# A change to a kernel

A Trainium2 kernel in raw Bass. Each change is traced through the code before it is run; then its result is given, and at the end why.

## The inputs

From the reference program:

~~~python
kernel_name = 'mk_decoder_preln_d1_seqx_r4_0e5453'
~~~

The reference program's inputs, by name, type and shape:

~~~text
x: float32 [8, 512, 256]
ctx_1024: float32 [8, 512, 256]
L0_attn_W_A: float32 [16, 256]
L0_attn_W_V: float32 [256, 256]
L0_attn_W_O: float32 [256, 256]
L0_attn_b_O: float32 [256]
L0_xattn_WK: float32 [256, 256]
L0_xattn_WV: float32 [256, 256]
L0_xattn_WQ: float32 [256, 256]
L0_ffn_router_w: float32 [256, 16]
L0_ffn_wg_r: float32 [16, 256, 64]
L0_ffn_wu_r: float32 [16, 256, 64]
L0_ffn_wd_r: float32 [16, 64, 256]
L0_ffn_wg_s: float32 [2, 256, 128]
L0_ffn_wu_s: float32 [2, 256, 128]
L0_ffn_wd_s: float32 [2, 128, 256]
~~~

## The kernel

This version passes the check below. Parts that the changes do not touch are left out, as marked.

~~~python
from contextlib import ExitStack
import concourse.bass as bass
from concourse import mybir
P = 128
ALU = mybir.AluOpType
ACT = mybir.ActivationFunctionType
AX = mybir.AxisListType
F32 = mybir.dt.float32
F16 = mybir.dt.float16
BF16 = mybir.dt.bfloat16
U32 = mybir.dt.uint32
I32 = mybir.dt.int32
B, S, E = 8, 512, 256
H, D = 16, 16
NE, MR = 16, 64
C = S // P
K2 = E // P
NSH = 2
PAIRS = NE * MR // P
MID = NSH + PAIRS
PAD = P
ZROW = PAD + S
EPS = 1e-5
NEG = -1e30
SLOTS = 3
X_H = 256.0
X_W = 64.0
X_Z = 4096.0
X_V = 16.0
X_MIX = 64.0
X_QK = 1024.0
X_Q = 256.0
X_VX = 16.0
X_P = 4096.0
X_MID = 16.0
TURNED = ["mix.0", "mix.1", "combT", "h2.0", "h2.1", "pt0", "pt1", "p0", "pt2", "p1", "pt3", "p2", "p3", "h3.0", "h3.1",
          "h1.0", "h1.1", "none"]
SCORE = ["z", "g0", "g1", "g2", "s0", "s1", "g3", "s2", "g4", "s3", "g5", "g6", "g7", "g8", "g9", "none"]
ROWS = ["logit", "v0", "v2", "u0", "o0", "o2", "u1", "u2", "u3", "u4", "u5", "u6", "u7", "u8", "u9", "none"]
AHEAD = 3
CONTEXT_AT = {4: (3, (0, 1)), 5: (3, (2, 3)), 6: (4, (0, 1)), 7: (4, (2, 3)), 8: (5, (0, 1, 2, 3))}
SAME_PAIR = {5: 2, 6: 4, 7: 6}
CONTEXT_IN = {2: 6, 3: 7}
UNITS = 4
class Signal:
    def __init__(self, sem, per_round, before=0):
        self.sem, self.per_round, self.before = sem, per_round, before
    def at(self, n, count):
        return n * self.per_round + (count + self.before)
class Banks:
    def __init__(self, order, banks, ready, taken):
        assert len(order) % 2 == 0
        self.order, self.banks = order, banks
        self.reached = {}
        n = len(order)
        self.ready, self.taken = Signal(ready, n, n), Signal(taken, n, n)
    def bank(self, use):
        return self.banks[self.order.index(use) % 2]
    def is_ready(self, it, use):
        return self.ready.at(it, self.order.index(use) + 1)
    def was_ready(self, it, use):
        return self.ready.at(it, self.order.index(use) + 1 - len(self.order))
    def is_taken(self, it, use):
        return self.taken.at(it, self.order.index(use) + 1)
    def is_free(self, it, use):
        return self.taken.at(it, self.order.index(use) - 1)
    def reach(self, eng, signal, it, use=None):
        key = (id(eng), signal is self.ready)
        at = self.reached.get(key, 0)
        to = len(self.order) if use is None else self.order.index(use)
        if to > at:
            eng.wait_ge(signal.sem, signal.at(it, at))
            eng.sem_inc(signal.sem, to - at)
        self.reached[key] = 0 if use is None else to + 1
    def fill(self, pe, it, use):
        self.reach(pe, self.ready, it, use)
        pe.wait_ge(self.taken.sem, self.is_free(it, use))
    def take(self, dve, it, use):
        self.reach(dve, self.taken, it, use)
    def begin(self, eng, signal, use):
        eng.sem_inc(signal.sem, self.order.index(use))
        self.reached[(id(eng), signal is self.ready)] = self.order.index(use)
def three_passes(pe, out, stationary, moving, start, stop, **kw):
    pe.matmul(out, stationary[0], moving[0], start=start, stop=False, **kw)
    pe.matmul(out, stationary[0], moving[1], start=False, stop=False, **kw)
    return pe.matmul(out, stationary[1], moving[0], start=False, stop=stop, **kw)
def decoder_layer(nc, x, xr, ctxT, wa, wv, wo, bo, wq, wk, wvx, rw, gu_s, wd_s, gu_r, wd_r, out):
    with ExitStack() as ctx:
        def sb(name, shape, dt=F32):
            return ctx.enter_context(nc.sbuf_tensor(name, shape, dt))
        def bank(name, shape=(P, 512), dt=F32):
            return ctx.enter_context(nc.psum_tensor(name, list(shape), dt))
        def sem(name):
            return ctx.enter_context(nc.semaphore(name))
        def sig(name, per_batch, before=0):
            return Signal(sem(name), per_batch, before)
# ... lines 97 to 106 left out
        NS, NR = 2 * NSH * P, 2 * PAIRS * P
# ... lines 108 to 131 left out
        mixT_by_k = sb("mixT", [P, K2, 2, S], F16)
        mixT = mixT_by_k[:].rearrange("p k a s -> p a k s")
        vx = sb("vx", [P, 2, C, E], F16)
        qT = sb("qT", [P, 2, K2, S], F16)
# ... lines 136 to 144 left out
        probT = sb("probT", [P, 2, 2, S], F16)
        h3 = sb("h3", [P, C, E])
        x_out = sb("x_out", [P, C, E])
        h3T = sb("h3T", [P, 2, K2, S], F16)
# ... lines 149 to 185 left out
        EARLY, MIDDLE = names.index("wk") + 1, names.index("rw")
        pieces = [(n, slice(None), slice(None)) for n in range(names.index("gu_r"))]
        pieces += [(names.index("gu_r"), slice(k, k + 1), slice(at, at + NR // 2))
                   for k in range(K2) for at in range(0, NR, NR // 2)]
        pieces += [(names.index("wd_r"), slice(at, at + PAIRS // 2), slice(None)) for at in range(0, PAIRS, PAIRS // 2)]
        borrowed = {"gu_s": (x_out, 0), "wd_s": (h3, 0), "wo": (h3, 2), "wvx": (x_res, 0)}
        stage = sb("stage", [P, sum(k * n for name, _, _, k, n in loads if name not in borrowed)])
        staged, at = {}, 0
        for name, _, _, k, n in loads:
            if name in borrowed:
                buffer, c = borrowed[name]
                flat = buffer[:, c:c + k * n // E].rearrange("p c e -> p (c e)")
            else:
                flat = stage[:, at:at + k * n]
                at += k * n
            staged[name] = flat.rearrange("p (k n) -> p k n", k=k)
        comb_rows = stage[:, 0:PAIRS * S].rearrange("p (q s) -> p q s", q=PAIRS)
        cT_ins = 4 * [cT_in[:], mid[:].rearrange("p a j s -> p (a j s)").bitcast(F32)[:, 0:K2 * S]
                  .rearrange("p (k s) -> p k s", k=K2)]
        cT_ins[7] = cT_in[:]
        cTs = [cT[:], w_q_k[:].rearrange("p w a k e -> p (w a k e)").rearrange("p (a k s) -> p a k s", a=2, k=K2)]
        pairs = [(qT[:], vx[:]),
                 (mixT_by_k[:].rearrange("p k a s -> p (k a s)").rearrange("p (a k s) -> p a k s", a=2, k=K2),
                  probT[:].rearrange("p a n (k e) -> p a (n k) e", e=E))]
        for n in range(3):
            q_v = [stage[:, 1024 * (2 * n + i):1024 * (2 * n + i + 1)].bitcast(F16) for i in range(2)]
            pairs.append((q_v[0].rearrange("p (a k s) -> p a k s", a=2, k=K2),
                          q_v[1].rearrange("p (a c e) -> p a c e", a=2, c=C)))
        pairs += [pairs[2], pairs[4], pairs[4]]
        turned = Banks(TURNED, [bank(f"turned{k}") for k in range(2)], sem("turned_ready"), sem("turned_taken"))
        score = Banks(SCORE, [bank(f"score{k}") for k in range(2)], sem("score_ready"), sem("score_taken"))
        rows = Banks(ROWS, [bank(f"rows{k}") for k in range(2)], sem("rows_ready"), sem("rows_taken"))
        wide = bank("wide", [P, 2, 512])
        comb_dram = nc.dram_tensor("comb_scratch", [NE, S], F32, kind="Internal").ap()
        q_dram = nc.dram_tensor("q_scratch", [B, P, 2 * K2 * S], F16, kind="Internal").ap()
        v_dram = nc.dram_tensor("v_scratch", [B, P, 2 * C * E], F16, kind="Internal").ap()
        z_dram = nc.dram_tensor("z_scratch", [B, 2 * H, ZROW], F16, kind="Internal").ap()
# ... lines 223 to 234 left out
        c_loaded = [sem(f"c_loaded{n}") for n in range(B)]
        ctx_stored = [sem(f"ctx_stored{n}") for n in range(B)]
        ctx_loaded = sig("ctx_loaded", 32)
        z_stored = sig("z_stored", 16)
# ... lines 239 to 247 left out
        c_split = sig("c_split", K2)
        ctx_ready = sig("ctx_ready", UNITS)
        ctx_hi = sig("ctx_hi", UNITS)
        ctx_taken = sig("ctx_taken", UNITS)
# ... lines 252 to 264 left out
        mix_taken = sem("mix_taken")
# ... lines 266 to 290 left out
        def hold(eng, signal, value):
            eng.wait_ge(signal.sem, value)
            eng.sem_inc(held[eng.engine], 1)
        def backwards(row):
            return row.rearrange("p (c t) -> p c t", t=P)[:, :, ::-1]
        def parts(t, *index):
            return [t[(slice(None), a, *index)] for a in range(2)]
# ... lines 298 to 309 left out
        def context_unit(n, u, half):
            if u < K2:
                return pairs[n][0][:, half, u], X_Q / X_QK
            return (pairs[n][1][:, half, 2 * (u - K2):2 * (u - K2) + 2].rearrange("p c e -> p (c e)"), X_VX / X_W)
        block = ctx.enter_context(nc.Block())
        @block.sync
        def _(sp):
            def load_x(b, turned_in=None):
                if turned_in is not None:
                    sp.wait_ge(turned.ready.sem, turned.is_ready(turned_in, "h1.1"))
                elif not isinstance(b, int) or b > 0:
                    sp.wait_ge(h1p_split.sem, h1p_split.at(b - 4, 1))
                sp.dma_start(x_in[:], xr[b].rearrange("(c p) e -> p c e", p=P)).then_inc(x_loaded.sem, 16)
            def load_residual(b):
                if not isinstance(b, int) or b > 0:
                    sp.wait_ge(rows.taken.sem, rows.is_taken(b, "o2"))
                sp.dma_start(x_bo[:], x[b].rearrange("(c p) e -> p c e", p=P)).then_inc(xb_loaded.sem, 16)
            def move_mix(b):
                for g in range(K2):
                    hold(sp, mix_split, mix_split.at(b - 1, g + 1))
                    sp.dma_start(mixT_by_k[:, g].rearrange("p a (c s) -> p (a c) s", s=P),
                                 mix[:, g].rearrange("p a c e -> p (a c e)"), transpose=True).then_inc(mixT_moved[g].sem, 16)
            def move_h1(b):
                sp.wait_ge(rows.ready.sem, rows.is_ready(b - 1, "v2"))
                hold(sp, h1p_split, h1p_split.at(b - 3, 1))
                sp.dma_start(h1T[:].rearrange("p a k (c s) -> p (a k c) s", s=P),
                             h1p[:].rearrange("p a k c e -> p (a k c e)"), transpose=True).then_inc(h1T_moved.sem, 16)
            def load_context(n):
                if n >= 2:
                    sp.wait_ge(c_split.sem, c_split.at(n - 2 if n < B - 1 else n - 1, K2))
                sp.dma_start(cT_ins[n], ctxT[n].rearrange("(k p) s -> p k s", p=P)).then_inc(c_loaded[n], 16)
            def store_context(n):
                sp.wait_ge(ctx_taken.sem, ctx_taken.at(n, UNITS))
                for dram, buf, inner in ((q_dram, pairs[n][0], "p a k s -> p (a k s)"),
                                         (v_dram, pairs[n][1], "p a c e -> p (a c e)")):
                    sp.dma_start(dram[n], buf.rearrange(inner)).then_inc(ctx_stored[n], 16)
            def fetch_context(it, b):
                if isinstance(b, int):
                    sp.wait_ge(ctx_stored[b], 32)
                sp.wait_ge(turned.ready.sem, turned.is_ready(it, "p3"))
                sp.dma_start(qT[:].rearrange("p a k s -> p (a k s)"), q_dram[b]).then_inc(ctx_loaded.sem, 16)
                sp.dma_start(vx[:].rearrange("p a c e -> p (a c e)"), v_dram[b]).then_inc(ctx_loaded.sem, 16)
            load_x(0)
            for n, (name, src, _, _, _) in enumerate(loads):
# ... lines 354 to 363 left out
            def iteration(it, f, m, d, n, c=None):
# ... lines 365 to 373 left out
                    sp.wait_ge(comb_stored.sem, comb_stored.at(it - 2, 16))
                    for at in range(0, PAIRS, PAIRS // 2):
                        for g in range(2):
                            rows_of = bass.AP(comb_dram.tensor, comb_dram.offset + (2 * at + g) * S,
                                              [[0, MR], [2 * S, PAIRS // 2], [1, S]])
                            sp.dma_start(comb_rows[MR * g:MR * g + MR, at:at + PAIRS // 2], rows_of)\
                                .then_inc(comb_loaded[2 * at // PAIRS].sem, 16)
                if d and n:
                    load_x(it + 1, 1 if c == 6 else None)
                if f and d:
                    load_residual(it)
                if f and m and not d:
                    load_context(4)
                    load_context(5)
                if f:
                    sp.wait_ge(z_stored.sem, z_stored.at(it, 16))
                    if not m:
                        sp.wait_ge(pads_stored, 16)
                    if m:
                        sp.wait_ge(mix_ready.sem, mix_ready.at(it - 1, 2))
                    for a in range(2):
                        src = z_dram[it, a * H:(a + 1) * H, PAD - P + 1:ZROW]
                        skewed = bass.AP(src.tensor, src.offset, [[1, P], [ZROW, H], [1, S]])
                        sp.dma_start(toep[:, a], skewed).then_inc(toep_loaded.sem, 16)
                if f and not d:
                    load_residual(it)
                if f and not m:
                    load_context(2)
                    load_context(3)
                    store_context(1)
                if n and m and not d:
                    load_x(it + 1, 0)
                if f and m and not d:
                    store_context(2)
                    store_context(3)
                    load_context(6)
                    store_context(4)
                    store_context(5)
                if c is not None:
                    store_context(c)
                    if c + 1 < B:
                        load_context(c + 1)
# ... lines 416 to 423 left out
            iteration(1, True, True, False, True)
            sp.wait_ge(w_lo, len(pieces))
            iterations(sp, iteration, 2)
            sp.wait_ge(y_stored.sem, y_stored.at(B, 0))
        @block.gpsimd
        def _(pool):
# ... lines 430 to 444 left out
            def reciprocal_deviation(b, n):
                hold(pool, aggr_done[n], aggr_done[n].at(b, 1))
                pool.tensor_scalar(var_eps[n][:], mean_var[n][:, :, 1], EPS, X_H ** -2, ALU.add,
                                   ALU.mult).then_inc(eps_added[n].sem, 1)
                pool.wait_ge(eps_added[n].sem, eps_added[n].at(b, 1))
                pool.tensor_tensor(rstd[n][:], var_eps[n][:], minus_half[:], ALU.pow).then_inc(rstd_done[n].sem, 1)
            def part_mid(b, j):
                pool.wait_ge(mid_hi.sem, mid_hi.at(b, j + 1))
                pool.tensor_tensor(mid[:, 1, j % SLOTS], gated[:, j % SLOTS], mid[:, 0, j % SLOTS],
                                   ALU.subtract).then_inc(mid_split.sem, 1)
            def add_bias(b):
                pool.wait_ge(bo_loaded, 16)
                pool.wait_ge(xb_loaded.sem, xb_loaded.at(b, 16))
                for c in range(C):
                    last = pool.tensor_tensor(x_bo[:, c], x_bo[:, c], b_o[:], ALU.add)
                last.then_inc(x_biased.sem, 1)
            def part_context_columns(n):
                for k in range(K2):
                    pool.wait_ge(c_hi.sem, c_hi.at(n, k + 1))
                    pool.tensor_tensor(cTs[n % 2][:, 1, k], cT_ins[n][:, k], cTs[n % 2][:, 0, k],
                                       ALU.subtract).then_inc(c_split.sem, 1)
# ... lines 466 to 494 left out
        def _(act):
            act.sem_inc(y_stored.sem, 16)
            def part_weights(some):
                for i in some:
                    n, k, at = pieces[i]
                    name, _, dst, _, _ = loads[n]
                    act.wait_ge(w_loaded[n], 16)
                    act.activation(dst[:, 0, k, at], staged[name][:, k, at], ACT.Copy, scale=X_W).then_inc(w_hi, 1)
            def part_product():
                for k in range(K2):
                    act.wait_ge(qk_product, k + 1)
                    act.activation(w_qk[:, 0, k], wide[:, k, 0:E], ACT.Copy,
                                   scale=X_QK / (X_W * X_W * 16)).then_inc(qk_hi, 1)
            def part_turned(it, b, dst, hi, use):
                for k in range(K2):
                    act.wait_ge(turned.ready.sem, turned.is_ready(it, f"{use}.{k}"))
                    act.activation(dst[:, 0, k], turned.bank(f"{use}.{k}")[:], ACT.Copy).then_inc(hi.sem, 1)
            def part_h1(b):
                act.wait_ge(h_ready[0].sem, h_ready[0].at(b, 2))
                if not isinstance(b, int) or b > 3:
                    act.wait_ge(h1T_moved.sem, h1T_moved.at(b - 4, 16))
                act.activation(h1p[:, 0].rearrange("p k c e -> p c k e"), x_in[:].rearrange("p c (k e) -> p c k e", k=K2),
                               ACT.Copy).then_inc(h1p_hi.sem, 1)
            def take_first_mix(g):
                act.wait_ge(mix_ready.sem, mix_ready.at(0, g + 1))
                act.activation(h2[:, :, P * g:P * g + P], wide[:, g].rearrange("p (c e) -> p c e", c=C), ACT.Copy,
                               scale=X_MIX / (X_Z * X_V)).then_inc(mix_taken, 1)
            def take_mix(b, g):
                act.wait_ge(mix_ready.sem, mix_ready.at(b, g + 1))
                act.activation(mix[:, g, 0].rearrange("p c e -> p (c e)"), wide[:, g], ACT.Copy,
                               scale=X_MIX / (X_Z * X_V)).then_inc(mix_hi.sem, 1)
            def part_values(it, b, c):
                act.wait_ge(rows.ready.sem, rows.is_ready(it, f"v{c}"))
                act.activation(val[:, 0, c:c + 2].rearrange("p c e -> p (c e)"), rows.bank(f"v{c}")[:], ACT.Copy,
                               scale=X_V / (X_H * X_W)).then_inc(val_hi.sem, 1)
            def part_context_columns(n):
                act.wait_ge(c_loaded[n], 16)
                if n >= 2:
                    act.wait_ge(ctx_ready.sem, ctx_ready.at(n - 2, UNITS))
                for k in range(K2):
                    act.activation(cTs[n % 2][:, 0, k], cT_ins[n][:, k], ACT.Copy).then_inc(c_hi.sem, 1)
            def part_context(n, units):
                if n in SAME_PAIR and 0 in units:
                    act.wait_ge(ctx_stored[SAME_PAIR[n]], 32)
                for u in units:
                    act.wait_ge(ctx_ready.sem, ctx_ready.at(n, u + 1))
                    dst, scale = context_unit(n, u, 0)
                    act.activation(dst, wide[:, u % 2], ACT.Copy, scale=scale).then_inc(ctx_hi.sem, 1)
            def exp_scores(it, b, c):
                act.wait_ge(score_maxed.sem, score_maxed.at(b, c + 1))
                n = P * (c + 1)
                act.activation(prob[:, c % 2, 0:n], score.bank(f"s{c}")[:, 0:n], ACT.Exp, bias=s_bias[:, c:c + 1],
                               scale=1 / (X_Q * X_H), accum_out=s_sum[:, c:c + 1]).then_inc(prob_ready.sem, 1)
            def part_prob(it, b, c):
                act.wait_ge(turned.ready.sem, turned.is_ready(it, f"pt{c}"))
                n = P * (c + 1)
                act.activation(probT[:, 0, c % 2, 0:n], turned.bank(f"pt{c}")[:, 0:n], ACT.Copy,
                               scale=X_P).then_inc(probT_hi.sem, 1)
            def tanh(it, b, j):
                act.wait_ge(mid_split.sem, mid_split.at(b, j + 1 - SLOTS))
                act.wait_ge(score.ready.sem, score.is_ready(it, f"g{j}"))
                act.activation(gated[:, j % SLOTS], score.bank(f"g{j}")[:], ACT.Tanh,
                               scale=0.5 / (X_H * X_W)).then_inc(tanh_done.sem, 1)
            def part_mid(b, j):
                act.wait_ge(gated_done.sem, gated_done.at(b, j + 1))
                act.activation(mid[:, 0, j % SLOTS], gated[:, j % SLOTS], ACT.Copy).then_inc(mid_hi.sem, 1)
            def part_z(b):
                if not isinstance(b, int) or b > 0:
                    act.wait_ge(z_stored.sem, z_stored.at(b, 0))
                act.wait_ge(score.taken.sem, score.is_taken(b, "z"))
                act.activation(z_parts[:, 0], z_exp[:], ACT.Copy, scale=z_rsum[:]).then_inc(z_hi.sem, 1)
            def keep_x(b):
                act.wait_ge(h_ready[2].sem, h_ready[2].at(b, 2))
                act.wait_ge(y_stored.sem, y_stored.at(b, 0))
                act.activation(x_out[:], x_res[:], ACT.Copy).then_inc(x_kept.sem, 1)
            def z_powers(b):
                act.wait_ge(z_maxed.sem, z_maxed.at(b, 2))
                act.activation(z_exp[:], backwards(score.bank("z")[0:H, :]), ACT.Exp, bias=z_bias[:],
                               scale=D ** -0.5 / (X_H * X_W), accum_out=z_sum[:]).then_inc(z_exped.sem, 1)
            def iteration(it, f, m, d, n, c=None):
                first = f and m and not d
                if first:
                    part_context(1, (0, 1))
                    part_weights(range(10, 12))
                    part_context(1, (2, 3))
                    part_weights(range(12, len(pieces)))
                if f and d and c != 6:
                    part_z(it)
                if d:
                    act.wait_ge(shifted.sem, shifted.at(it - 2, 2))
                    act.activation(e2[:], e2_in[:], ACT.Exp).then_inc(l_exped.sem, 1)
                    act.activation(l_exp[:], l_shift[:], ACT.Exp).then_inc(l_exped.sem, 1)
                if f and (not d or c == 6):
                    z_powers(it)
                    part_z(it)
                if first:
                    part_context_columns(2)
                    part_context_columns(3)
                for g in range(K2):
                    if first:
                        take_first_mix(g)
                    elif m:
                        take_mix(it - 1, g)
                if f:
                    part_values(it, it, 0)
                if first:
                    act.wait_ge(ctx_stored[1], 32)
                    part_turned(it, it - 1, mixT, mixT_hi, "mix")
                if f:
                    part_values(it, it, 2)
                if f and not m:
                    part_context(0, (0, 1))
                    part_context_columns(1)
                    part_context(0, (2, 3))
                    part_weights(range(MIDDLE, 10))
                if d:
                    keep_x(it - 2)
                if c is not None:
                    part_context_columns(c)
                for j in range(AHEAD):
                    if c is not None and j == 1:
                        part_context(c, range(UNITS))
                    if d:
                        if j:
                            part_mid(it - 2, j - 1)
                        tanh(it, it - 2, j)
                if first:
                    act.wait_ge(w_lo, len(pieces))
                    part_context(2, range(UNITS))
                if m:
                    part_turned(it, it - 1, h2T, h2T_hi, "h2")
                    exp_scores(it, it - 1, 0)
                    exp_scores(it, it - 1, 1)
                for j in range(AHEAD, MID):
                    if d and j < MID - 1:
                        part_mid(it - 2, j - 1)
                    if d:
                        tanh(it, it - 2, j)
                    if d and j == MID - 1:
                        part_mid(it - 2, j - 1)
                    if m and j < C + AHEAD:
                        part_prob(it, it - 1, j - AHEAD)
                        if j - 1 < C:
                            exp_scores(it, it - 1, j - 1)
                    if n and d and j == 6:
                        part_h1(it + 1)
                    if first and j == AHEAD:
                        part_context_columns(4)
                    if first and j in CONTEXT_AT:
                        k, units = CONTEXT_AT[j]
                        part_context(k, units)
                        if (k, units[-1]) == (3, UNITS - 1):
                            part_context_columns(5)
                if m:
                    part_turned(it, it - 1, h3T, h3T_hi, "h3")
                if d:
                    part_mid(it - 2, MID - 1)
                if n and d:
                    z_powers(it + 1)
                elif n:
                    part_turned(it, it + 1, h1T, h1T_hi, "h1")
            part_weights(range(EARLY))
            part_turned(-1, 0, h1T, h1T_hi, "h1")
            part_product()
            part_weights(range(EARLY, MIDDLE))
            part_context_columns(0)
            iteration(0, True, False, False, True)
            iterations(act, iteration)
        @block.vector
        def _(dve):
            turned.begin(dve, turned.taken, "h1.0")
            for banks in (score, rows):
                dve.sem_inc(banks.taken.sem, len(banks.order))
            for n in range(3):
                dve.sem_inc(h_ready[n].sem, 1)
            dve.sem_inc(y_taken.sem, 4)
            def part_weights(some):
                for i in some:
                    n, k, at = pieces[i]
                    name, _, dst, _, _ = loads[n]
                    dve.wait_ge(w_hi, i + 1)
                    dve.scalar_tensor_tensor(dst[:, 1, k, at], staged[name][:, k, at], X_W, dst[:, 0, k, at],
                                             ALU.mult, ALU.subtract).then_inc(w_lo, 1)
            def part_product():
                for k in range(K2):
                    dve.wait_ge(qk_hi, k + 1)
                    dve.scalar_tensor_tensor(w_qk[:, 1, k], wide[:, k, 0:E], X_QK / (X_W * X_W * 16), w_qk[:, 0, k],
                                             ALU.mult, ALU.subtract).then_inc(qk_lo, 1)
            def statistics(n, src, blocks):
                for c in blocks:
                    last = dve.bn_stats(stats[n][:, c], src[:, c])
                return last
            def aggregate(b, n, last):
                last.then_inc(stats_done[n].sem, 1)
                hold(dve, stats_done[n], stats_done[n].at(b, 1))
                for c in range(C):
                    last = dve.bn_aggr(mean_var[n][:, c], stats[n][:, c])
                last.then_inc(aggr_done[n].sem, 1)
            def normalise(b, it, n, src, dst):
                if n:
                    dve.wait_ge(turned.ready.sem, turned.was_ready(it, f"h{n + 1}.1"))
                dve.wait_ge(rstd_done[n].sem, rstd_done[n].at(b, 1))
                for c in range(C):
                    last = dve.tensor_scalar(dst[:, c], src[:, c], mean_var[n][:, c, 0:1], rstd[n][:, c:c + 1],
                                             ALU.subtract, ALU.mult)
                    if c % 2:
                        last.then_inc(h_ready[n].sem, 1)
            def part_turned(it, b, dst, hi, use):
                for k in range(K2):
                    turned.take(dve, it, f"{use}.{k}")
                    dve.wait_ge(hi.sem, hi.at(b, k + 1))
                    dve.tensor_tensor(dst[:, 1, k], turned.bank(f"{use}.{k}")[:], dst[:, 0, k],
                                      ALU.subtract).then_inc(turned.taken.sem, 1)
            def part_h1(b):
                dve.wait_ge(h1p_hi.sem, h1p_hi.at(b - 3, 1))
                hi, lo = (h1p[:, a].rearrange("p k c e -> p c k e") for a in range(2))
                dve.tensor_tensor(lo, x_in[:].rearrange("p c (k e) -> p c k e", k=K2), hi,
                                  ALU.subtract).then_inc(h1p_split.sem, 1)
            def part_mix(b, g):
                dve.wait_ge(mix_hi.sem, mix_hi.at(b - 1, g + 1))
                hi, lo = (mix[:, g, a].rearrange("p c e -> p (c e)") for a in range(2))
                dve.scalar_tensor_tensor(lo, wide[:, g], X_MIX / (X_Z * X_V), hi, ALU.mult,
                                         ALU.subtract).then_inc(mix_split.sem, 1)
            def z_max(b):
                score.take(dve, b, "z")
                dve.wait_ge(score.ready.sem, score.is_ready(b, "z"))
                dve.reduce_max(z_nmax[:], score.bank("z")[0:H, :], AX.X, negate=True).then_inc(z_maxed.sem, 1)
                dve.wait_ge(z_maxed.sem, z_maxed.at(b, 1))
                dve.tensor_scalar(z_bias[:], z_nmax[:], D ** -0.5 / (X_H * X_W), None,
                                  ALU.mult).then_inc(z_maxed.sem, 1)
            def part_values(it, b, c):
                rows.take(dve, it, f"v{c}")
                dve.wait_ge(val_hi.sem, val_hi.at(b, c // 2 + 1))
                dve.scalar_tensor_tensor(val[:, 1, c:c + 2].rearrange("p c e -> p (c e)"), rows.bank(f"v{c}")[:],
                                         X_V / (X_H * X_W), val[:, 0, c:c + 2].rearrange("p c e -> p (c e)"),
                                         ALU.mult, ALU.subtract).then_inc(rows.taken.sem, 1)
            def part_context(n, units):
                for u in units:
                    dve.wait_ge(ctx_hi.sem, ctx_hi.at(n, u + 1))
                    hi, scale = context_unit(n, u, 0)
                    lo, _ = context_unit(n, u, 1)
                    dve.scalar_tensor_tensor(lo, wide[:, u % 2], scale, hi, ALU.mult,
                                             ALU.subtract).then_inc(ctx_taken.sem, 1)
            def score_max(it, b, c):
                score.take(dve, it, f"s{c}")
                dve.wait_ge(score.ready.sem, score.is_ready(it, f"s{c}"))
                dve.reduce_max(s_nmax[:, c:c + 1], score.bank(f"s{c}")[:, 0:P * (c + 1)], AX.X,
                               negate=True).then_inc(row_max.sem, 1)
                dve.wait_ge(row_max.sem, row_max.at(b, c + 1))
                dve.tensor_scalar(s_bias[:, c:c + 1], s_nmax[:, c:c + 1], 1 / (X_Q * X_H), None,
                                  ALU.mult).then_inc(score_maxed.sem, 1)
            def score_sum(it, b, c):
                dve.wait_ge(prob_ready.sem, prob_ready.at(b, c + 1))
                dve.tensor_scalar(s_scaled[:, c:c + 1], s_sum[:, c:c + 1], X_P * X_VX, None,
                                  ALU.mult).then_inc(prob_scaled.sem, 1)
                dve.wait_ge(prob_scaled.sem, prob_scaled.at(b, c + 1))
                dve.reciprocal(s_rsum[:, c:c + 1], s_scaled[:, c:c + 1]).then_inc(score.taken.sem, 1)
            def part_prob(it, b, c):
                turned.take(dve, it, f"pt{c}")
                dve.wait_ge(probT_hi.sem, probT_hi.at(b, c + 1))
                n = P * (c + 1)
                dve.scalar_tensor_tensor(probT[:, 1, c % 2, 0:n], turned.bank(f"pt{c}")[:, 0:n], X_P,
                                         probT[:, 0, c % 2, 0:n], ALU.mult, ALU.subtract).then_inc(turned.taken.sem, 1)
            def attended(it, c):
                turned.take(dve, it, f"p{c}")
                dve.wait_ge(score.taken.sem, score.is_taken(it, f"s{c}"))
                dve.wait_ge(turned.ready.sem, turned.is_ready(it, f"p{c}"))
                dve.scalar_tensor_tensor(x_res[:, c], turned.bank(f"p{c}")[:, 0:E], s_rsum[:, c:c + 1], x_res[:, c],
                                         ALU.mult, ALU.add).then_inc(turned.taken.sem, 1)
# ... lines 764 to 784 left out
            def gate(it, b, j):
                open_gate(it, b, j)
                pass_gate(it, b, j)
            def route(it, b):
                rows.take(dve, it, "logit")
                dve.wait_ge(rows.ready.sem, rows.is_ready(it, "logit"))
                dve.tensor_scalar(logit[:], rows.bank("logit")[:, 0:C * NE].rearrange("p (c e) -> p c e", c=C),
                                  1 / (X_H * X_W), None, ALU.mult).then_inc(rows.taken.sem, 1)
                hold(dve, rows.taken, rows.is_taken(it, "logit"))
                for c in range(C):
                    last = dve.max(top[:, c], logit[:, c])
                last.then_inc(topped.sem, 1)
                hold(dve, topped, topped.at(b, 1))
                for c in range(C):
                    last = dve.max_index(top_i[:, c], top[:, c], logit[:, c])
                last.then_inc(top_found.sem, 1)
                dve.tensor_tensor(e2_in[:], top[:, :, 1], top[:, :, 0], ALU.subtract).then_inc(shifted.sem, 1)
                dve.tensor_tensor(l_shift[:], logit[:], top[:, :, 0:1].to_broadcast([P, C, NE]),
                                  ALU.subtract).then_inc(shifted.sem, 1)
                dve.wait_ge(top_found.sem, top_found.at(b, 1))
                dve.tensor_copy(top_f[:], top_i[:, :, 0:2]).then_inc(weighed.sem, 1)
            def z_invert(b):
                dve.wait_ge(z_exped.sem, z_exped.at(b, 1))
                dve.tensor_scalar(z_scaled[:], z_sum[:], 1 / X_Z, None, ALU.mult).then_inc(z_summed.sem, 1)
                dve.wait_ge(z_summed.sem, z_summed.at(b, 1))
                dve.reciprocal(z_rsum[:], z_scaled[:]).then_inc(score.taken.sem, 1)
            def part_z(b):
                dve.wait_ge(z_hi.sem, z_hi.at(b, 1))
                dve.scalar_tensor_tensor(z_parts[:, 1], z_exp[:], z_rsum[:], z_parts[:, 0], ALU.mult,
                                         ALU.subtract).then_inc(z_split.sem, 1)
# ... lines 815 to 834 left out
            def take_comb(it):
                turned.take(dve, it, "combT")
                dve.wait_ge(turned.ready.sem, turned.is_ready(it, "combT"))
                dve.tensor_copy(combT[:], turned.bank("combT")[0:NE, :]).then_inc(turned.taken.sem, 1)
            def x_statistics(b, blocks=range(C)):
                if 0 in blocks:
                    dve.wait_ge(x_loaded.sem, x_loaded.at(b, 16))
                last = statistics(0, x_in, blocks)
                if C - 1 in blocks:
                    aggregate(b, 0, last)
            def iteration(it, f, m, d, n, c=None):
                first = f and m and not d
                if first:
                    part_context(1, (0, 1))
                    part_weights(range(10, 12))
                    part_context(1, (2, 3))
                    part_weights(range(12, len(pieces)))
                if f and d and c != 6:
                    z_invert(it)
                if d:
                    turned.take(dve, it, "combT")
                    route(it, it - 2)
                if f and (not d or c == 6):
                    z_max(it)
                    z_invert(it)
                if f:
                    part_z(it)
                if d and not m:
                    score.take(dve, it, "g0")
                    rows.take(dve, it, "u0")
                    gate(it, it - 2, 0)
                    score.take(dve, it, "g1")
                    rows.take(dve, it, "u1")
                if d:
                    weigh(it - 2)
                if d and m:
                    part_mix(it - 1, 0)
                if d:
                    combine(it - 2)
                if d and m:
                    part_mix(it - 1, 1)
                if f:
                    part_values(it, it, 0)
                if first:
                    part_turned(it, it - 1, mixT, mixT_hi, "mix")
                if f:
                    part_values(it, it, 2)
                if f and not m:
                    part_context(0, (0, 1))
                    x_statistics(1)
                    part_context(0, (2, 3))
                    normalise(1, 0, 0, x_in, x_in)
                    part_weights(range(MIDDLE, 10))
                if d:
                    take_comb(it)
                if d and m:
                    gate(it, it - 2, 0)
                if m:
                    dve.wait_ge(x_biased.sem, x_biased.at(it - 1, 1))
                    dve.wait_ge(x_kept.sem, x_kept.at(it - 2, 1))
# ... lines 895 to 904 left out
                if c is not None:
                    part_context(c, range(UNITS))
                if d:
                    gate(it, it - 2, 1)
                if first:
                    part_context(2, (0, 1))
                if m:
                    normalise(it - 1, it, 1, x_res, h2)
                if first:
                    part_context(2, (2, 3))
                if d:
                    open_gate(it, it - 2, 2)
# ... lines 917 to 990 left out
        def _(pe):
# ... lines 992 to 995 left out
            def turn(it, use, src):
                for k in range(K2):
                    turned.fill(pe, it, f"{use}.{k}")
                    for c in range(C):
                        last = pe.transpose(turned.bank(f"{use}.{k}")[:, P * c:P * c + P], src[:, c, P * k:P * k + P],
                                            ident[:])
                    last.then_inc(turned.ready.sem, 1)
# ... lines 1003 to 1014 left out
            def project(it, use, src, w):
                rows.fill(pe, it, use)
                for c in range(2):
                    at = P * (int(use[-1]) + c)
                    for k in range(K2):
                        last = three_passes(pe, rows.bank(use)[:, E * c:E * c + E], parts(src, k, slice(at, at + P)),
                                            parts(w, k, slice(None)), start=(k == 0), stop=(k == K2 - 1))
                last.then_inc(rows.ready.sem, 1)
            def project_mix(it, first):
                for use in ("o0", "o2"):
                    rows.fill(pe, it, use)
# ... lines 1026 to 1035 left out
                    last.then_inc(rows.ready.sem, 1)
            def context(n, units):
                if 0 in units:
                    pe.wait_ge(c_split.sem, c_split.at(n, K2))
                for u in units:
                    if ctx_taken.at(n, u - 1) > 0:
                        pe.wait_ge(ctx_taken.sem, ctx_taken.at(n, u - 1))
                    for c in range(2):
                        for k in range(K2):
                            if u < K2:
                                if c:
                                    continue
                                last = three_passes(pe, wide[:, u], parts(w_qk, k, slice(P * u, P * u + P)),
                                                    parts(cTs[n % 2], k, slice(None)), start=(k == 0),
                                                    stop=(k == K2 - 1))
                            else:
                                at = P * (2 * (u - K2) + c)
                                last = three_passes(pe, wide[:, u % 2, E * c:E * c + E],
                                                    parts(cTs[n % 2], k, slice(at, at + P)),
                                                    parts(w_vx, k, slice(None)), start=(k == 0), stop=(k == K2 - 1))
                    last.then_inc(ctx_ready.sem, 1)
# ... lines 1057 to 1065 left out
            def z_product(b):
                score.fill(pe, b, "z")
                for k in range(K2):
                    last = three_passes(pe, score.bank("z")[0:H, :], parts(w_a, k, slice(None)),
                                        parts(h1T, k, slice(None)), start=(k == 0), stop=(k == K2 - 1))
                last.then_inc(score.ready.sem, 1)
            def toeplitz(it, b, g):
                if g == 0:
                    pe.wait_ge(toep_loaded.sem, toep_loaded.at(b, 32))
                    pe.wait_ge(rows.taken.sem, rows.is_taken(it - 1, "v2"))
                pe.wait_ge(y_taken.sem, y_taken.at(b, g - 3))
                for n in range(H // 2):
                    head = H // 2 * g + n
                    acc = wide[:, g].rearrange("p (c h d) -> p c h d", c=C, d=D)[:, :, n]
                    for delta in range(C):
                        last = three_passes(pe, acc[:, delta:C, :], parts(toep, head, slice(P * delta, P * delta + P)),
                                            parts(val, slice(0, C - delta), slice(D * head, D * head + D)),
                                            start=(delta == 0), stop=(delta == C - 1), skip_group_check=True)
                last.then_inc(mix_ready.sem, 1)
# ... lines 1085 to 1093 left out
            def turn_probs(it, b, c):
                turned.fill(pe, it, f"pt{c}")
                pe.wait_ge(prob_ready.sem, prob_ready.at(b, c + 1))
                for t in range(c + 1):
                    last = pe.transpose(turned.bank(f"pt{c}")[:, P * t:P * t + P], prob[:, c % 2, P * t:P * t + P],
                                        ident[:])
                last.then_inc(turned.ready.sem, 1)
            def attend(it, c):
                turned.fill(pe, it, f"p{c}")
                pe.wait_ge(turned.taken.sem, turned.is_taken(it, f"pt{c}"))
                for t in range(c + 1):
                    last = three_passes(pe, turned.bank(f"p{c}")[:, 0:E], parts(probT, c % 2, slice(P * t, P * t + P)),
                                        parts(vx, t, slice(None)), start=(t == 0), stop=(t == c))
                last.then_inc(turned.ready.sem, 1)
            def gate_up(it, j):
                halves = ((0, score, f"g{j}"), (P, rows, f"u{j}"))
                for at, banks, use in halves[::-1] if j == AHEAD else halves:
                    banks.fill(pe, it, use)
                    for k in range(K2):
                        last = three_passes(pe, banks.bank(use)[:],
                                            parts(w_gu, k, slice(2 * P * j + at, 2 * P * j + at + P)),
                                            parts(h3T, k, slice(None)), start=(k == 0), stop=(k == K2 - 1))
                    last.then_inc(banks.ready.sem, 1)
            def turn_comb(it):
                turned.fill(pe, it, "combT")
                pe.wait_ge(weighed.sem, weighed.at(it - 2, 8))
                for c in range(C):
                    last = pe.transpose(turned.bank("combT")[0:NE, P * c:P * c + P], comb[:, c], ident[:])
                last.then_inc(turned.ready.sem, 1)
            def down(b, j):
                pe.wait_ge(mid_split.sem, mid_split.at(b, j + 1))
                for c in range(C):
                    last = three_passes(pe, wide[:, c // 2, E * (c % 2):E * (c % 2) + E],
                                        parts(mid, j % SLOTS, slice(P * c, P * c + P)), parts(w_d, j, slice(None)),
                                        start=(j == 0 and c % 2 == 0), stop=(j == MID - 1), skip_group_check=True)
                if j == MID - 1:
                    last.then_inc(y_ready.sem, 1)
            def iteration(it, f, m, d, n, c=None):
                first = f and m and not d
                if d and (not f or c == 6):
                    logits(it)
                if f and (not d or c == 6):
                    pe.wait_ge(turned.taken.sem, turned.is_taken(it - 1, "h1.1"))
                    z_product(it)
                if f and d:
                    project(it, "v0", h1T, w_v)
                if m:
                    pe.wait_ge(ctx_taken.sem, ctx_taken.at(1 if first else 5 if c == 6 else 6 if c == 7 else B - 1, UNITS))
                    toeplitz(it, it - 1, 0)
                    toeplitz(it, it - 1, 1)
                if f:
                    project(it, "v2" if d else "v0", h1T, w_v)
                if first:
                    pe.wait_ge(mix_taken, K2)
                    turn(it, "mix", h2)
                if f and not d:
                    project(it, "v2", h1T, w_v)
                if f and not m:
                    context(0, range(UNITS))
                if d and m:
                    turn_comb(it)
                if d:
                    gate_up(it, 0)
                if m:
                    project_mix(it, first)
                if c is not None:
                    context(c, range(UNITS))
                if d:
                    gate_up(it, 1)
# ... lines 1163 to 1166 left out
                if d and m:
                    if c is not None:
                        pe.wait_ge(ctx_taken.sem, ctx_taken.at(c, UNITS))
                    down(it - 2, 0)
                if d:
                    gate_up(it, 2)
                if d and not m:
                    down(it - 2, 1)
                if first:
                    context(2, range(UNITS))
                if m:
                    turn_halves(it, "h2", h2, h_ready[1], it - 1)
                if d and m:
                    down(it - 2, 1)
                if m:
                    pe.wait_ge(ctx_loaded.sem, ctx_loaded.at(it - 1, 0))
                    if first:
                        pe.wait_ge(ctx_taken.sem, ctx_taken.at(0, UNITS))
                    pe.wait_ge(turned.taken.sem, turned.is_taken(it, "h2.1"))
                    scores(it, 0)
                    scores(it, 1)
                for j in range(AHEAD, MID):
                    if d:
                        gate_up(it, j)
                    if m:
                        at = j - AHEAD
                        if at < C:
                            turn_probs(it, it - 1, at)
# ... lines 1195 to 1198 left out
                        if not d and 0 <= at - 1 < C:
                            attend(it, at - 1)
                    if first and j in CONTEXT_AT:
                        context(*CONTEXT_AT[j])
                    if d and m and j <= C:
                        down(it - 2, j - 1)
                    if d and (C + 1 if m else AHEAD) < j < MID - 1:
                        down(it - 2, j - 2)
                if d and not m:
# ... lines 1208 to 1216 left out
                elif n:
                    pe.wait_ge(h_ready[0].sem, h_ready[0].at(it + 1, 2))
                    turn(it, "h1", x_in)
                if d:
                    down(it - 2, MID - 2)
                if n and d:
                    turned.reach(pe, turned.ready, it)
                    rows.reach(pe, rows.ready, it)
                    logits(it + 1)
                if d:
                    down(it - 2, MID - 1)
                if f and not m:
                    context(1, range(UNITS))
                if not (n and d):
                    for banks in (turned, rows, score):
                        banks.reach(pe, banks.ready, it)
            pe.wait_ge(h_ready[0].sem, h_ready[0].at(0, 2))
            turn(-1, "h1", x_in)
            turned.reach(pe, turned.ready, -1)
            pe.wait_ge(w_lo, EARLY)
            for n in range(K2):
                for k in range(K2):
                    last = three_passes(pe, wide[:, n, 0:E], parts(w_q, k, slice(P * n, P * n + P)),
                                        parts(w_k, k, slice(None)), start=(k == 0), stop=(k == K2 - 1))
                last.then_inc(qk_product, 1)
# ... lines 1242 to 1244 left out
            iteration(1, True, True, False, True)
            pe.wait_ge(w_lo, len(pieces))
            for it, c in CONTEXT_IN.items():
                iteration(it, True, True, True, True, c)
            with pe.Fori(2 + len(CONTEXT_IN), B - 1) as it:
                iteration(it, True, True, True, True)
            iteration(B - 1, True, True, True, False)
            iteration(B, False, True, True, False)
            iteration(B + 1, False, False, True, False)
def kernel(x, ctx_1024, L0_attn_W_A, L0_attn_W_V, L0_attn_W_O, L0_attn_b_O, L0_xattn_WK, L0_xattn_WV,
# ... lines 1255 to 1259 left out
    def gate_up_columns(g, u):
        n, d, m = g.shape
        g, u = (np.transpose(np.asarray(w), (1, 0, 2)).reshape(d, n * m // P, 1, P) for w in (g, u))
        return np.ascontiguousarray(np.concatenate([g, u], axis=2).reshape(d, 2 * n * m))
# ... lines 1264 to 1281 left out
    args = [nc.dram_tensor(f"in_{n}", a.shape, mybir.dt.from_np(a.dtype), kind="ExternalInput").ap()
            for n, a in arrays.items()]
    out = nc.dram_tensor("out_0", (B, S, E), F32, kind="ExternalOutput").ap()
# ... lines 1285 to 1288 left out
~~~

## The check

Each version is built for the chip and then run in the instruction-level simulator with its race detector on. The run must end, and the outputs must be finite and agree with the reference within bounds. A version can fail by a data race, a semaphore race, a deadlock, NaN or inf, wrong values, a read of memory that it has not written, or a refusal by the build. The simulator fills memory that was never written with NaN and refuses most reads of bytes that still belong to an earlier tile.

## Change 1, to the kernel above

~~~diff
--- before.py
+++ after.py
@@ -204,9 +204,7 @@
                   .rearrange("p (k s) -> p k s", k=K2)]
         cT_ins[7] = cT_in[:]
         cTs = [cT[:], w_q_k[:].rearrange("p w a k e -> p (w a k e)").rearrange("p (a k s) -> p a k s", a=2, k=K2)]
-        pairs = [(qT[:], vx[:]),
-                 (mixT_by_k[:].rearrange("p k a s -> p (k a s)").rearrange("p (a k s) -> p a k s", a=2, k=K2),
-                  probT[:].rearrange("p a n (k e) -> p a (n k) e", e=E))]
+        pairs = [(qT[:], vx[:]), (h3T[:], probT[:].rearrange("p a n (k e) -> p a (n k) e", e=E))]
         for n in range(3):
             q_v = [stage[:, 1024 * (2 * n + i):1024 * (2 * n + i + 1)].bitcast(F16) for i in range(2)]
             pairs.append((q_v[0].rearrange("p (a k s) -> p a k s", a=2, k=K2),
@@ -383,6 +381,7 @@
                 if f and d:
                     load_residual(it)
                 if f and m and not d:
+                    store_context(1)
                     load_context(4)
                     load_context(5)
                 if f:
@@ -400,7 +399,6 @@
                 if f and not m:
                     load_context(2)
                     load_context(3)
-                    store_context(1)
                 if n and m and not d:
                     load_x(it + 1, 0)
                 if f and m and not d:
@@ -576,8 +574,6 @@
                 if first:
                     part_context(1, (0, 1))
                     part_weights(range(10, 12))
-                    part_context(1, (2, 3))
-                    part_weights(range(12, len(pieces)))
                 if f and d and c != 6:
                     part_z(it)
                 if d:
@@ -587,21 +583,22 @@
                 if f and (not d or c == 6):
                     z_powers(it)
                     part_z(it)
-                if first:
-                    part_context_columns(2)
-                    part_context_columns(3)
                 for g in range(K2):
                     if first:
+                        part_context_columns(2 + g)
                         take_first_mix(g)
                     elif m:
                         take_mix(it - 1, g)
                 if f:
                     part_values(it, it, 0)
                 if first:
-                    act.wait_ge(ctx_stored[1], 32)
+                    part_context(1, (2,))
                     part_turned(it, it - 1, mixT, mixT_hi, "mix")
+                    part_context(1, (3,))
                 if f:
                     part_values(it, it, 2)
+                if first:
+                    part_weights(range(12, len(pieces)))
                 if f and not m:
                     part_context(0, (0, 1))
                     part_context_columns(1)
@@ -632,6 +629,8 @@
                         tanh(it, it - 2, j)
                     if d and j == MID - 1:
                         part_mid(it - 2, j - 1)
+                    if first and j == AHEAD:
+                        act.wait_ge(ctx_stored[1], 32)
                     if m and j < C + AHEAD:
                         part_prob(it, it - 1, j - AHEAD)
                         if j - 1 < C:
@@ -847,8 +846,6 @@
                 if first:
                     part_context(1, (0, 1))
                     part_weights(range(10, 12))
-                    part_context(1, (2, 3))
-                    part_weights(range(12, len(pieces)))
                 if f and d and c != 6:
                     z_invert(it)
                 if d:
@@ -876,9 +873,13 @@
                 if f:
                     part_values(it, it, 0)
                 if first:
+                    part_context(1, (2,))
                     part_turned(it, it - 1, mixT, mixT_hi, "mix")
+                    part_context(1, (3,))
                 if f:
                     part_values(it, it, 2)
+                if first:
+                    part_weights(range(12, len(pieces)))
                 if f and not m:
                     part_context(0, (0, 1))
                     x_statistics(1)
@@ -1138,14 +1139,20 @@
                 if f and d:
                     project(it, "v0", h1T, w_v)
                 if m:
-                    pe.wait_ge(ctx_taken.sem, ctx_taken.at(1 if first else 5 if c == 6 else 6 if c == 7 else B - 1, UNITS))
+                    if first:
+                        pe.wait_ge(ctx_taken.sem, ctx_taken.at(1, 2))
+                    else:
+                        pe.wait_ge(ctx_taken.sem, ctx_taken.at(5 if c == 6 else 6 if c == 7 else B - 1, UNITS))
                     toeplitz(it, it - 1, 0)
                     toeplitz(it, it - 1, 1)
                 if f:
                     project(it, "v2" if d else "v0", h1T, w_v)
                 if first:
+                    pe.wait_ge(mix_taken, 1)
+                    context(1, (2,))
                     pe.wait_ge(mix_taken, K2)
                     turn(it, "mix", h2)
+                    context(1, (3,))
                 if f and not d:
                     project(it, "v2", h1T, w_v)
                 if f and not m:
@@ -1226,7 +1233,7 @@
                 if d:
                     down(it - 2, MID - 1)
                 if f and not m:
-                    context(1, range(UNITS))
+                    context(1, (0, 1))
                 if not (n and d):
                     for banks in (turned, rows, score):
                         banks.reach(pe, banks.ready, it)
~~~

### Trace

1. The hunks in order.
 - `pairs[1]`: the q part of context 1 moves from the `mixT_by_k` storage to `h3T[:]`; the v part stays on `probT`.
 - SP, iteration 1: `store_context(1)` now comes before `load_context(4)`. Its old place, after `load_context(3)` in iteration 0, is removed.
 - ACT, first: `part_context(1, (2, 3))` and `part_weights(range(12, ...))` leave the head.
 - ACT: `part_context_columns(2)` and `(3)` move into the `g` loop as `part_context_columns(2 + g)`, ahead of `take_first_mix(g)`.
 - ACT: the wait on `ctx_stored[1]` leaves the mix turn. Units 2 and 3 are taken around `part_turned(... "mix")`, and the weights follow `part_values(it, it, 2)`.
 - ACT: `act.wait_ge(ctx_stored[1], 32)` is added at `j == AHEAD`.
 - DVE: the same move of units 2, 3 and the weights.
 - PE: before the toeplitz products, the first iteration waits only for `ctx_taken.at(1, 2)`. `context(1, (2,))` follows `mix_taken` 1, and `context(1, (3,))` follows `turn(it, "mix", h2)`.
 - PE, end of iteration 0: `context(1, (0, 1))` replaces all four units.

2. Shape and storage of the new pair. `h3T` is `[P, 2, K2, S]` F16, the same shape as `qT`. `context_unit(1, u, half)` indexes `[:, half, u]`, giving `[P, 512]`, which matches `wide[:, u % 2]`. The q store uses "p a k s -> p (a k s)", 2*2*512 = 2048 elements, equal to a row of `q_dram`. No allocation grows. The operands are legal as ACT and DVE outputs in SBUF.

3. Does a use of `h3T` collide with the context values? The first printed writer of `h3T` as itself is `part_turned(it, it - 1, h3T, h3T_hi, "h3")` in iteration 1, after the `j` loop. ACT has waited for `ctx_stored[1]` at 32 at `j == 3` by then. Both 16s of the store are needed, so the DMA reads of `h3T` and `probT` have ended. The same wait precedes `part_prob(1, 0, 0)`, the first writer of `probT` in that loop.

4. Counter arithmetic for contexts. `ctx_ready`, `ctx_hi` and `ctx_taken` have `per_round` 4 and `before` 0. Context 0 brings `ctx_ready` to 4. At the end of iteration 0, units 0 and 1 of context 1 bring it to 6. Before them, `c_split.at(1, 2)` = 4 is required; columns(1) runs on ACT between the two halves of `part_context(0, ...)` in iteration 0, so it does not depend on the moved code.

5. PE in iteration 1: are the shared `wide` banks safe? The toeplitz wait is `ctx_taken.at(1, 2)` = 6, so units 0 and 1 have been read from both banks. ACT supplies `ctx_hi` 5 and 6 at its head through `part_context(1, (0, 1))`, and DVE supplies the takes with its own. `toeplitz(1, 0, 0)` writes `wide[:, 0]`, `toeplitz(1, 0, 1)` writes `wide[:, 1]`, and `mix_ready` rises by one for each. Unit 2 goes to `wide[:, 0]`; it needs `mix_taken` >= 1, meaning ACT has read that bank. Unit 3 goes to `wide[:, 1]`; the preceding `pe.wait_ge(mix_taken, K2)` demands `mix_taken` >= 2. The bank accesses are ordered.

6. Is the removal of `store_context(1)` from iteration 0 circular for SP? It waits for `ctx_taken.at(1, 4)` = 8. `load_context(2)` and `load_context(3)` stay in iteration 0 and wait for `c_split` at 2 and 4, both obtained before this region. The toep load behind the moved store in iteration 1 serves the toeplitz of iteration 2. SP therefore does not have to finish this store before the iteration 1 toeplitz.

7. ACT in iteration 1, run by hand. The head takes units 0 and 1, then weight pieces 10 and 11. `z_powers(1)` and `part_z(1)` follow. Then comes the loop:
 - g = 0: `part_context_columns(2)`. It needs `c_loaded[2]` and `ctx_ready.at(0, UNITS)` = 4, which holds. Two `c_hi` increments follow. `take_first_mix(0)` waits for `mix_ready.at(0, 1)`, then raises `mix_taken` to 1.
 - g = 1: `part_context_columns(3)` is first. It executes `act.wait_ge(ctx_ready.sem, ctx_ready.at(n - 2, UNITS))` with n = 3, which is at(1, 4) = 4 + 4 = 8. Only afterwards does `take_first_mix(1)` raise `mix_taken` to 2.

8. Can `ctx_ready` reach 8 while ACT stands there? It is 6 on entry. `context(1, (2,))` needs `mix_taken` >= 1, which is met, and `ctx_taken.at(1, 1)` = 5, also met. It increments to 7. The eighth increment is the `last.then_inc(ctx_ready.sem, 1)` of `context(1, (3,))`. PE reaches that call only past `pe.wait_ge(mix_taken, K2)` with K2 = 256 // 128 = 2. The second `mix_taken` increment belongs to `take_first_mix(1)`, behind the blocked wait on the same ACT instruction stream.

9. Could another increment break the circle? `context` is the only printed incrementer of `ctx_ready`, and context 2 comes later on PE than unit 3. `take_first_mix` is the only printed incrementer of `mix_taken`. An initial offset on `ctx_ready` would contradict the exact wait `ctx_ready.at(n, u + 1)`, value 1 for the first unit. The Trainium skill's architecture page says each engine has its own instruction stream and synchronises through semaphores; nothing lets ACT step past a wait to a later activation. The circle is closed: ACT waits for 8 on `ctx_ready`, PE waits for 2 on `mix_taken`.

10. In the earlier version all four units of context 1 were issued by PE in iteration 0, before any mix wait, so the same `ctx_ready` value of 8 did not depend on `mix_taken`. The split has created the dependence.

11. Remaining places. On DVE, unit 2's take waits for `ctx_hi` 7, which comes from ACT after the blocked point, so DVE also stops, at the latest there. Pool's part of columns 3 waits for `c_hi` from ACT. SP stops at `store_context(1)`, lacking `ctx_taken` 8. None of these can release either side. The left-out parts of `project_mix`, `scores` and `turn_halves` lie later on PE than the stopped wait.

12. Weighing. The storage swap is covered by the wait for `ctx_stored[1]`, and the PSUM reuse by `mix_taken`. The circle between `part_context_columns(3)` and unit 3 of context 1 occurs on every schedule in iteration 1. No earlier race appears in the printed lines. The forecast is a deadlock, with ACT and PE waiting on each other.

Verdict before the run: it deadlocks (chance of passing: 2 in 100).

### Result

The version deadlocked.

~~~text
DeadlockException: Deadlock detected!
simulate(): machine quiescent with 28 timeline(s) still parked — deadlock:
  core 0 I-1659: parked on SemWait { wait: SyncWait { sync_type: semaphore, id: 182, ant_name: Some("val_hi"), wait_mode: sem_ge_imm, wait_value: Some(3), wait_reg: None }, receive_overhead_ns: 7 }
  core 0 I-3969: parked on SemWait { wait: SyncWait { sync_type: semaphore, id: 184, ant_name: Some("mix_taken"), wait_mode: sem_ge_imm, wait_value: Some(2), wait_reg: None }, receive_overhead_ns: 12 }
  core 0 I-397: parked on SemWait { wait: SyncWait { sync_type: semaphore, id: 166, ant_name: Some("c_hi"), wait_mode: sem_ge_imm, wait_value: Some(7), wait_reg: None }, receive_overhead_ns: 35 }
[cut]
~~~

## Trying a fix

Step 8 found the circle. The `mix_taken` 2 message is PE before `context(1, (3,))`; `c_hi` 7 is Pool at context 3, and `val_hi` 3 likely DVE at `part_values(1, 1, 0)`. ACT's `ctx_ready` wait is in the cut part. Columns 3 must follow unit 3's capture.

~~~diff
--- before.py
+++ after.py
@@ -584,7 +584,8 @@
                     z_powers(it)
                     part_z(it)
+                if first:
+                    part_context_columns(2)
                 for g in range(K2):
                     if first:
-                        part_context_columns(2 + g)
                         take_first_mix(g)
                     elif m:
@@ -596,4 +597,5 @@
                     part_turned(it, it - 1, mixT, mixT_hi, "mix")
                     part_context(1, (3,))
+                    part_context_columns(3)
                 if f:
                     part_values(it, it, 2)
~~~

ACT now raises `mix_taken` to 2 with only `ctx_ready` 6 required, so PE can turn the mix and issue unit 3. The wait for 8 in `part_context_columns(3)` then follows the capture that already needs 8, and still protects `cTs[1]`. The order of `c_hi` increments is unchanged. Pool receives columns 3 later; its left-out order, and left-out uses of `h3T` or early weight needs, are the remaining risks. No storage is added. Chance of passing: 85 in 100.

The patched version passed the check.

The run confirms that the circle is gone and shows no second fault; the patched version was not run on a chip. The patch cures the fault and keeps the split and the `h3T` storage, giving up columns 3 ahead of the second mix take. "Columns 3 must follow unit 3's capture" is too strong: after `take_first_mix(1)`, PE can bring `ctx_ready` to 8 without that capture. Pool's and DVE's places rest on printed waits and on the counts per round of `c_hi` and `val_hi`, whose declarations are left out. That ACT's `ctx_ready` wait stands in the cut part is inferred from the code; the parked waits for `mix_taken` 2 and `c_hi` 7 agree with it.

## Why change 1 failed

Two in-order streams may not each wait for an increment that stands behind the other's wait; the waits in `part_context_columns` and before `context(1, (3,))` give this rule. Before the change, `context(1, range(UNITS))` in iteration 0 kept the count of 8 independent of `mix_taken`. A chip would hang too, because the Trainium skill's hang guide names unsatisfiable semaphore waits as a cause; not run.

The trace in hindsight. The forecast was right, and steps 7 and 8 decided it. Step 11 put DVE's stop "at the latest there", at `ctx_hi` 7; the `val_hi` entry at 3 likely places it earlier, in `part_values(1, 1, 0)`, which the wording allows. SP's stop at `store_context(1)` in step 11 is in no printed entry and passes lines left out. Step 3's cover for the `h3T` storage was not reached by the deadlocked run; the patched version ran with that storage and passed the check.

To carry over. When a change splits a producer's units around a wait on another engine, recompute each older wait for the full count on that engine, such as `ctx_ready.at(n - 2, UNITS)`, and check that it does not precede the increment that the producer now waits for.
